# Rank phase of the edge sort shared between two engines with a third PSUM pair, and the accumulator clear and node-feature load rescheduled

A Trainium2 kernel in raw Bass, reviewed for correctness before it was run.

## The reference

~~~python
import numpy as np
import jax
import jax.numpy as jnp
def _softmax(x, axis=-1):
    return jax.nn.softmax(x, axis=axis)
def _gelu(x):
    return jax.nn.gelu(x, approximate=True)
def _silu(x):
    return jax.nn.silu(x)
def _sigmoid(x):
    return jax.nn.sigmoid(x)
def _layernorm(x, axis=-1, eps=1e-05):
    m = jnp.mean(x, axis=axis, keepdims=True)
    v = jnp.var(x, axis=axis, keepdims=True)
    return (x - m) / jnp.sqrt(v + eps)
def _scatter_add(tgt, idx, src, axis=0):
    return tgt.at[idx].add(src)
def _segment_sum(src, seg, n):
    return jax.ops.segment_sum(src, seg, n)
kernel_name = 'mk_gnn_resnorm_d2_gnn_r16_66db2a'
def setup_inputs(seed: int=0):
    np.random.seed(seed)
    _w = jnp.asarray
    def _rec_inputs():
        import jax
        import jax.numpy as jnp
        _gk = jax.random.key(seed)
        x = -0.0003713 + 1 * jax.random.normal(jax.random.fold_in(_gk, 1), (3125, 256), jnp.float32)
        src = jax.random.randint(jax.random.fold_in(_gk, 2), (100000,), 0, 3125, jnp.int32)
        dst = jnp.minimum((3125 * jax.random.uniform(jax.random.fold_in(_gk, 3), (100000,)) ** 2.0).astype(jnp.int32), 49999)
        _o = jnp.argsort(dst, stable=True)
        src = src[_o]
        dst = dst[_o]
        edge_type_4 = jax.random.randint(jax.random.fold_in(_gk, 12), (100000,), 0, 4, jnp.int32)
        return (x, src, dst, edge_type_4)
    x, src, dst, edge_type_4 = _rec_inputs()
    def _L0_gnn_setup():
        import jax, jax.numpy as jnp
        import numpy as np
        N_NODES = 3125
        key = jax.random.key(seed)
        k1, k2, k3 = jax.random.split(key, 3)
        x = jax.random.normal(k1, (N_NODES, 256), dtype=jnp.float32)
        W = jax.random.normal(k2, (256, 256), dtype=jnp.float32) * (1.0 / np.sqrt(256))
        edge_index = jax.random.randint(k3, (2, 100000), 0, N_NODES, dtype=jnp.int64)
        return {'x': x, 'W': W, 'edge_index': edge_index}
    _L0_gnn_all = _L0_gnn_setup()
    _L0_gnn_in = {k: v for k, v in _L0_gnn_all.items() if k in ('W',)}
    del _L0_gnn_all
    def _L1_gnn_setup():
        import jax, jax.numpy as jnp
        import numpy as np
        N_NODES = 3125
        N_EDGES = 50000
        DIM = 256
        DEPTH = 4
        N_REL = 4
        EPS = 1e-05
        def _rgcn_layer(X, W, root, bias, gamma, beta, src, dst, etype, inv_deg):
            h = jnp.einsum('ni,rio->rno', X, W)
            msg = h[etype, src] * inv_deg[:, None]
            agg = jax.ops.segment_sum(msg, dst, num_segments=X.shape[0])
            out = agg + X @ root + bias
            mu = jnp.mean(out, axis=-1, keepdims=True)
            var = jnp.mean(jnp.square(out - mu), axis=-1, keepdims=True)
            out = (out - mu) * jax.lax.rsqrt(var + EPS) * gamma + beta
            out = jax.nn.elu(out)
            return out + X
        key = jax.random.key(seed)
        ks = jax.random.split(key, 8)
        scale = 1.0 / np.sqrt(DIM)
        return {'node_embedding': jax.random.normal(ks[0], (N_NODES, DIM), jnp.float32), 'weights': jax.random.normal(ks[1], (DEPTH, N_REL, DIM, DIM), jnp.float32) * scale, 'roots': jax.random.normal(ks[2], (DEPTH, DIM, DIM), jnp.float32) * scale, 'biases': jax.random.normal(ks[3], (DEPTH, DIM), jnp.float32) * 0.01, 'ln_gamma': jnp.ones((DEPTH, DIM), jnp.float32), 'ln_beta': jnp.zeros((DEPTH, DIM), jnp.float32), 'edge_index': jax.random.randint(ks[4], (2, N_EDGES), 0, N_NODES, jnp.int32), 'edge_type': jax.random.randint(ks[5], (N_EDGES,), 0, N_REL, jnp.int32)}
    _L1_gnn_all = _L1_gnn_setup()
    _L1_gnn_in = {k: v for k, v in _L1_gnn_all.items() if k in ('weights', 'roots', 'biases', 'ln_gamma', 'ln_beta')}
    del _L1_gnn_all
    return {'x': x, 'src': src, 'dst': dst, 'edge_type_4': edge_type_4, 'L0_gnn_W': _L0_gnn_in['W'], 'L1_gnn_weights': _L1_gnn_in['weights'], 'L1_gnn_roots': _L1_gnn_in['roots'], 'L1_gnn_biases': _L1_gnn_in['biases'], 'L1_gnn_ln_gamma': _L1_gnn_in['ln_gamma'], 'L1_gnn_ln_beta': _L1_gnn_in['ln_beta']}
def reference(x, src, dst, edge_type_4, L0_gnn_W, L1_gnn_weights, L1_gnn_roots, L1_gnn_biases, L1_gnn_ln_gamma, L1_gnn_ln_beta):
    import jax
    import jax.numpy as jnp
    def _L0_gnn_ref(x, W, edge_index):
        import jax, jax.numpy as jnp
        import numpy as np
        N_NODES = 3125
        N = x.shape[0]
        src, dst = (edge_index[0], edge_index[1])
        h = x @ W
        deg = jax.ops.segment_sum(jnp.ones_like(dst, dtype=h.dtype), dst, num_segments=N)
        deg_inv_sqrt = jnp.where(deg > 0, jax.lax.rsqrt(jnp.maximum(deg, 1)), 0.0)
        norm = deg_inv_sqrt[src] * deg_inv_sqrt[dst]
        msgs = h[src] * norm[:, None]
        out = jax.ops.segment_sum(msgs, dst, num_segments=N)
        return out
    def _L1_gnn_ref(node_embedding, weights, roots, biases, ln_gamma, ln_beta, edge_index, edge_type):
        import jax, jax.numpy as jnp
        import numpy as np
        N_NODES = 3125
        N_EDGES = 50000
        DIM = 256
        DEPTH = 4
        N_REL = 4
        EPS = 1e-05
        def _rgcn_layer(X, W, root, bias, gamma, beta, src, dst, etype, inv_deg):
            h = jnp.einsum('ni,rio->rno', X, W)
            msg = h[etype, src] * inv_deg[:, None]
            agg = jax.ops.segment_sum(msg, dst, num_segments=X.shape[0])
            out = agg + X @ root + bias
            mu = jnp.mean(out, axis=-1, keepdims=True)
            var = jnp.mean(jnp.square(out - mu), axis=-1, keepdims=True)
            out = (out - mu) * jax.lax.rsqrt(var + EPS) * gamma + beta
            out = jax.nn.elu(out)
            return out + X
        src, dst = (edge_index[0], edge_index[1])
        cnt = jnp.zeros((node_embedding.shape[0], N_REL), node_embedding.dtype)
        cnt = cnt.at[dst, edge_type].add(1.0)
        inv_deg = 1.0 / jnp.maximum(cnt[dst, edge_type], 1.0)
        X = node_embedding
        for l in range(DEPTH):
            X = _rgcn_layer(X, weights[l], roots[l], biases[l], ln_gamma[l], ln_beta[l], src, dst, edge_type, inv_deg)
        return X
    edge_index = jnp.stack([src, dst])
    x = _layernorm(x + _L0_gnn_ref(x, L0_gnn_W, edge_index), axis=-1)
    x = _layernorm(x + _L1_gnn_ref(x, L1_gnn_weights, L1_gnn_roots, L1_gnn_biases, L1_gnn_ln_gamma, L1_gnn_ln_beta, edge_index, edge_type_4), axis=-1)
    return x
_drawn_inputs = setup_inputs
def setup_inputs(seed=0):
    import zlib
    import numpy as np
    out = dict(_drawn_inputs(seed))
    spreads = {'L1_gnn_ln_gamma': (1.0, 0.2), 'L1_gnn_ln_beta': (0.0, 0.1)}
    factors = {'L1_gnn_biases': 8.0}
    for name, (base, spread) in spreads.items():
        noise = np.random.default_rng([zlib.crc32(name.encode()), seed]).standard_normal(out[name].shape)
        drawn = base * np.exp(spread * noise) if base else spread * noise
        out[name] = jnp.asarray(drawn.astype(out[name].dtype))
    for name, factor in factors.items():
        out[name] = (out[name] * factor).astype(out[name].dtype)
    return out
~~~

## The kernel before

This version passed the check below.

Parts that the change does not touch are left out, as marked.

~~~python
import concourse.bass as bass
from concourse import mybir
from contextlib import ExitStack
def build_program(nc, x, src, dst, etype, w0, weights, roots, biases, gammas, betas, out,
                  h0_table, h_tables, inv_dram, x1_dram, placed_dram):
    f32, f16, i32 = mybir.dt.float32, mybir.dt.float16, mybir.dt.int32
    ALU = mybir.AluOpType
    ACT = mybir.ActivationFunctionType
    AXX = mybir.AxisListType.X
    N, D = x.shape
    E = src.shape[0]
    L, R = weights.shape[0], weights.shape[1]
    P = 128
    NW = -(-N // P)
    TAIL = N - (NW - 1) * P
    NPAD = NW * P
    KT = D // P
    EP = 125
    EC = E // EP
    assert EP * EC == E
    KH, H = 2, 3
    K = KH * H
    NDE = E * K // NW
    NT = (E - NDE + NW * (P - 1)) // P
    DT = (NDE + NW * H * (P - 1)) // P
    DT += (NT + DT) % 2
    NTA = NT + DT
    NB = NW * (1 + H)
    ND = NW * H
    HALF = 8
    BODY = 2 * HALF
    MSGS = 16
    RING = MSGS + 4
    WINS = 8
    AW = KH * R * P
    AF = 4
    OH = 4
    HITS = 4
    FB = 22
    FEW = 4
    DA = 5
    NOWHERE = 2 * AW
    assert NOWHERE + AW <= 6 * 512
    done_at = [(j + 1) * NT // NW for j in range(NW)]
    NPS = 4
    SB = 8
    SU = 2 * SB
    SM = 5
    SS = SB - SM
    SR = 2 * SM
    HB = NTA // 2
    WB = NT // 2
    assert HB * 2 == NTA and WB * 2 == NT and HB <= 512 and EC % SU == 0
    CW = 5
    NC = NW // CW
    SLOT = (0, 1, 0, 1, 2)
    CD = CW * D
    EPS = 1e-5
    LOWBITS = 9
    LOW = 1 << LOWBITS
    placed_dram = nc.dram_tensor("placed_rows", (P * NTA, 2), f32, kind="Internal").ap()
    count_dram = nc.dram_tensor("count_blocks", (ND, P, AW), f32, kind="Internal").ap()
    ctx = ExitStack()
    with ctx:
        def sb(name, shape, dt=f32):
            return ctx.enter_context(nc.sbuf_tensor(name, shape, dt))
        def sem(name):
            return ctx.enter_context(nc.semaphore(name))
# ... lines 69 to 81 left out
        X = sb("X", [P, NW * D])
# ... lines 83 to 89 left out
        EM = 32
# ... lines 91 to 122 left out
        TURNS = (R - 1) * D // 4
        assert DT <= 2 * TURNS and TURNS % FEW == 0
        slots = [msg[:, k, :] for k in range(MSGS)] + [hout[:, CW - 1, k * D:(k + 1) * D]
                                                       for k in range(RING - MSGS)]
        y_win, e_win, x_win = (hout[:, 3, k * D:(k + 1) * D] for k in range(3))
        at = [0]
        def tmp(cols, dt=f32):
            a = arena[0:EP, at[0]:at[0] + cols]
            at[0] += cols
            return a if dt is f32 else a.bitcast(dt)
        src_i, dst_i, typ_i = tmp(EC, i32), tmp(EC, i32), tmp(EC, i32)
        t1_i, t2_i = tmp(EC, i32), tmp(EC, i32)
        hits = (src_i.bitcast(f16)[:, 0:EC], src_i.bitcast(f16)[:, EC:2 * EC],
                tmp(EC // 2, f16), tmp(EC // 2, f16))
        runs = (dst_i.bitcast(f32), t2_i.bitcast(f32), tmp(EC))
        one_row = typ_i.bitcast(f32)
        in_col, upto_col = runs[0][0:NB, :], runs[1][0:NB, :]
        first_i = in_col.bitcast(i32)
        first_hi, first_lo = (runs[2][0:NB, k * EC // 2:(k + 1) * EC // 2].bitcast(f16)
                              for k in range(2))
        HC = EC // 2
        in_halves = (lambda a: a.rearrange("p (h c) -> p h c", h=2))
        EX = EC + SB
        d_hi, record, pos = tmp(EC // 2, f16), tmp(2 * EC), tmp(EC)
        record = record.rearrange("p (c v) -> p c v", v=2)
        val_a, val_b = record[:, :, 0], record[:, :, 1]
        row = pos.bitcast(i32)
        d_lo, rel_win, pos_hi, pos_lo = tmp(EX), tmp(EX), tmp(EC), tmp(EX)
        rw_flat = tmp(SU * R * NW // 2, f16)
        s_hi, d_place = rw_flat[:, 0:EC], rw_flat[:, EC:2 * EC]
        rw_hot = rw_flat.rearrange("p (b s n) -> p b s n", b=2, s=SB)
        assert at[0] <= 12800
        tile_hot = (arena[0:EP, 0:SR * NTA // 2].bitcast(f16)
                    .rearrange("p (s n) -> p s n", s=SR))
        assert SR * NTA // 2 <= 5 * EC + EC // 2 + EC
        cells = emat[0:EP, :, :].rearrange("p a b -> p (a b)").bitcast(f16)
        batch = SB * P
        lane_hot, node_hot = (cells[:, k * 2 * batch:(k + 1) * 2 * batch]
                              .rearrange("p (b s n) -> p b s n", b=2, s=SB) for k in range(2))
        slot_a, slot_b = (cells[:, 4 * batch + k * SR * P:4 * batch + (k + 1) * SR * P]
                          .rearrange("p (s n) -> p s n", s=SR) for k in range(2))
        assert 4 * batch + 2 * SR * P <= 2 * EM * P
        flat = emat[:, :, :].rearrange("p a b -> p (a b)")
        placed = flat[:, 0:2 * NTA].rearrange("p (t v) -> p t v", v=2)
        assert 2 * NTA + NT + DT <= EM * P
        win_ge = flat[0:NW, 2 * NTA:2 * NTA + NT]
        begun_ge = flat[0:ND, 2 * NTA + NT:2 * NTA + NT + DT]
        a_i, b_i, c_i, e_i = (msg[:, 4 * k:4 * k + 4, :].rearrange("p a b -> p (a b)")[:, 0:NTA]
                              .bitcast(i32) for k in range(4))
        pairs = [flat[:, k * (P * R + P * KH) // 2:(k + 1) * (P * R + P * KH) // 2].bitcast(f16)
                 for k in range(OH)]
        key_hot = [v[:, 0:P * R] for v in pairs]
# ... lines 175 to 207 left out
        order_step = sb("order_step", [P, NW])
        leaving = sb("leaving", [EP, 2 * SS, 2])
        pick = small(NW, NW, slot=2)
        order_col = sb("order_col", [NW, 1])
        first_col = sb("first_col", [NW, 1])
        t_start = small(P, NB, slot=2)
        t_first = sb("t_first", [P, NW])
        pair_a, pair_b = (msg[:, 4 * k:4 * k + 3, :].rearrange("p a b -> p (a b)")[:, 0:NW * NW]
                          .rearrange("p (w v) -> p w v", w=NW) for k in range(2))
        cnt = sb("cnt", [P, R * NW])
        inv = sb("inv", [P, R * NW])
        inv_t = sb("inv_t", [R * NW, P])
        deg = sb("deg", [P, NW])
        deg1 = sb("deg1", [P, NW])
        deg_s = sb("deg_s", [P, NW])
        psum = ctx.enter_context(nc.psum_tensor("psum", [P, 8 * 512], f32))
        banks = [psum[:, i * 512:(i + 1) * 512] for i in range(8)]
        assert 2 * AW <= 6 * 512 and EC // 2 <= 512
        col_ps = psum[:, 6 * 512:8 * 512].rearrange("p (h c) -> p h c", h=2)[:, :, 0:EC // 2]
        rank_ps = [psum[:, s * 1024:(s + 1) * 1024].rearrange("p (h c) -> p h c", h=2)
                   [:, :, 0:EC // 2] for s in range(2)]
        dense_ps = banks[4:6]
        agg_ps = banks[0:NPS]
        xt_ps = banks[0:2]
        even_ps, odd_ps = banks[6], banks[7]
        win_t_ps, root_ps, win_ps = even_ps, odd_ps, (odd_ps, even_ps)
        w0_ps = (banks[2], banks[3], banks[4])
        sa_ps, sb_ps, cnt_ps, misc_ps, inv_ps = banks[0:2], banks[2:4], banks[4], banks[5], banks[6]
        s_edges = sem("s_edges")
        s_x = sem("s_x")
        s_w0 = sem("s_w0")
        s_w = sem("s_w")
        s_root = sem("s_root")
        s_gb = sem("s_gb")
        s_const = sem("s_const")
        s_pool = sem("s_pool")
# ... lines 244 to 269 left out
        s_apart = sem("s_apart")
        s_h0 = sem("s_h0")
        s_lane = sem("s_lane")
        s_ab = sem("s_ab")
# ... lines 274 to 279 left out
        s_var = sem("s_var")
        s_wsd = sem("s_wsd")
        s_xn = sem("s_xn")
        s_xc = sem("s_xc")
        s_tw = sem("s_tw")
        s_xe = sem("s_xe")
        s_hm = sem("s_hm")
        s_half = sem("s_half")
        s_half_out = sem("s_half_out")
        s_ev = sem("s_ev")
        s_hs = sem("s_hs")
        s_fin = sem("s_fin")
        s_fsd = sem("s_fsd")
        s_rank = sem("s_rank")
        s_hit = sem("s_hit")
        s_counted = sem("s_counted")
        s_wcol = sem("s_wcol")
        s_wmm = sem("s_wmm")
        s_clear = sem("s_clear")
        s_cleared = sem("s_cleared")
        s_rows = sem("s_rows")
        s_scat = [sem(f"s_scat{b}") for b in range(2)]
        s_back = sem("s_back")
        s_win = sem("s_win")
        s_decoded = sem("s_decoded")
        s_sparse = sem("s_sparse")
        s_oh = sem("s_oh")
        s_built = sem("s_built")
        s_free = sem("s_free")
        s_weight = sem("s_weight")
        s_stored = [sem(f"s_stored{h}") for h in range(2)]
# ... lines 311 to 317 left out
        MM0 = BODY
        ACC0 = NPS
        BUF = 2
        SORT0 = SU
        ONE0 = 1
        NFIRST, NSTEP, NFIN = 3, 5, 5
# ... lines 324 to 330 left out
        def dense_tile(j, i):
            d = done_at[j - 1] if j else 0
            return d + 1 + i * 16 // (K * R) if j else 14 + i * 7 // (K * R)
        def put(work, t, step):
            work.setdefault(t, []).append(step)
        def run(work, t):
            for step in work.get(t, ()):
                step()
        def apart(eng):
            eng.sem_inc(s_apart, 1)
        @block.sync
        def _(sp):
            for lst, at_ in ((src, src_i), (dst, dst_i), (etype, typ_i)):
                sp.dma_start(at_, lst.rearrange("(p t) -> p t", p=EP)).then_inc(s_edges, 16)
            xv = X[:, :].rearrange("p (w d) -> p w d", w=NW)
            sp.dma_start(xv[:, 0:NW - 1, :],
                         x[0:(NW - 1) * P, :].rearrange("(w p) d -> p w d", p=P)).then_inc(s_x, 16)
            sp.wait_ge(s_xpad, 1)
            sp.dma_start(xv[0:TAIL, NW - 1, :], x[(NW - 1) * P:N, :]).then_inc(s_x, 16)
            sp.dma_start(w0_sb[:, :, :], w0.rearrange("(k p) o -> p k o", p=P)).then_inc(s_w0, 16)
            placed_rows = placed_dram.rearrange("(p t) v -> p t v", p=P)
            sp.wait_ge(s_clear, 1)
            sp.dma_start(placed_rows, placed).then_inc(s_cleared, 16)
            def load_weights(l):
                for k in range(KT):
                    sp.dma_start(w_sb[:, k, :, :],
                                 weights[bass.ds(l, 1), :, k * P:(k + 1) * P, :]
                                 .rearrange("l r p o -> p (l r) o")).then_inc(s_w, 16)
            def load_root(l):
                sp.dma_start(root_sb[:, :, :],
                             roots[bass.ds(l, 1), :, :].rearrange("l (k p) o -> p (l k) o", p=P)
                             ).then_inc(s_root, 16)
                sp.dma_start(bias_sb[:, :], biases[bass.ds(l, 1), :]).then_inc(s_root, 16)
            def load_affine(l):
                for v, to in ((gammas, gamma_sb), (betas, beta_sb)):
                    sp.dma_start(to[:, :], v[bass.ds(l, 1), :].to_broadcast([P, D])
                                 ).then_inc(s_gb, 16)
            load_weights(0)
# ... lines 369 to 373 left out
            for b in range(2):
                sp.wait_ge(s_scat[b], EC // SU * (16 * SS))
            sp.wait_ge(s_sorted, 1)
            sp.dma_start(placed, placed_rows).then_inc(s_back, 16)
            with sp.Fori(0, NC) as c:
                for j in range(CW):
                    sp.wait_ge(s_h0, c * CW + (j + 1))
                    sp.dma_start(h0_view[bass.ds(c * CW + j, 1), :, :]
                                 .rearrange("w p o -> (w p) o"),
                                 hout[:, j, 0:D]).then_inc(s_hw[j], 16)
            sp.wait_ge(s_inv_s, 1)
            sp.dma_start(inv_dram[:, :], inv_t[:, :]).then_inc(s_inv_w, 16)
            sp.wait_ge(s_inv_w, 16)
            sp.dma_start(inv_b, inv_dram.rearrange("(a r) d -> a (r d)", a=1)
                         .to_broadcast([P, R * NPAD])).then_inc(s_inv_b, 16)
            def load_cache(q):
                for i in range(K):
# ... lines 391 to 461 left out
        def _(pool):
            pool.memset(X[:, (NW - 1) * D:NW * D], 0.0).then_inc(s_xpad, 1)
            pool.iota(iota[:, :], [[1, R * P]], base=0, channel_multiplier=0,
                      allow_small_or_imprecise_dtypes=True)
# ... lines 466 to 469 left out
            pool.memset(ones[:, :], 1.0)
            pool.memset(before[:, :], 1.0).then_inc(s_pool, 1)
            pool.memset(ident[:, :], 0.0).then_inc(s_pool, 1)
            pool.wait_ge(s_pool, 1)
            pool.affine_select(out=before[:, :], in_=before[:, :], compare_op=ALU.is_gt, fill=0.0,
                               base=0, pattern=[[1, EP]], channel_multiplier=-1)
            pool.wait_ge(s_pool, 2)
            pool.affine_select(out=ident[:, :], in_=ident[:, :], compare_op=ALU.not_equal,
                               fill=1.0, base=0, pattern=[[-1, P]], channel_multiplier=1
                               ).then_inc(s_const, 1)
            pool.memset(flat[:, 0:2 * NTA], 0.0).then_inc(s_clear, 1)
            pool.wait_ge(s_cleared, 16)
            with pool.Fori(0, EC // SU) as i:
                for b in range(2):
                    pool.wait_ge(s_rows, i * 2 + (b + 1))
                    apart(pool)
                    for m in range(SS):
                        n = b * SS + m
                        pool.indirect_dma_start(
                            out=placed_dram[:, :],
                            out_offset=bass.IndirectOffsetOnAxis(ap=idx[0:EP, n:n + 1], axis=0),
                            in_=leaving[:, n, :],
                            in_offset=None).then_inc(s_scat[b], 16)
            def gather(q, table, rows):
                if q == 0:
                    pool.wait_ge(s_sparse, 1)
                    for j in range(CW):
                        pool.wait_ge(s_hw[j], 16 * NC)
                else:
                    pool.wait_ge(s_hs, (q * NW + ONE0) * 16)
                for t in range(NT):
                    n = q * NT + t
                    if n >= RING:
                        pool.wait_ge(s_mm, MM0 + n + 1 - RING)
                    pool.indirect_dma_start(
                        out=slots[n % RING], out_offset=None, in_=table[:, :],
                        in_offset=bass.IndirectOffsetOnAxis(ap=rows[:, t:t + 1], axis=0)
                    ).then_inc(s_msg[n % RING], 16)
            pool.wait_ge(s_h0, NW)
            pool.memset(acc, 0.0).then_inc(s_acc, ACC0)
            gather(0, h0_table, g_src)
            for q in range(1, L + 1):
                gather(q, h_tables[q % 2], g_rel)
        @block.tensor
        def _(pe):
            pe.wait_ge(s_const, 1)
            pe.sem_inc(s_hmm, BUF)
            def transpose_window(w):
                c, j = divmod(w, CW)
                pe.wait_ge(s_xt, w + (BUF if j == 0 else BUF - 1))
                for k in range(KT):
                    tp = pe.transpose(xt_ps[j % 2][:, k * P:(k + 1) * P],
                                      X[:, w * D + k * P:w * D + (k + 1) * P], ident[:, :])
                tp.then_inc(s_tp, 1)
            def multiply_window(w):
                s = SLOT[w % CW]
                pe.wait_ge(s_xt, w + BUF + 1)
                pe.wait_ge(s_hev, w + BUF - 1)
# ... lines 528 to 531 left out
            def column_counts(w, n, first):
                k = first + w
                pe.wait_ge(s_hit, k + 1)
                for h in range(2):
                    mm = pe.matmul(col_ps[0:n, h, :], one_col[:, NB - 1 - w:NB - 1 - w + n],
# ... lines 537 to 556 left out
                pe.wait_ge(s_w0, 16)
                transpose_window(0)
                for w in range(NW // 2):
                    first_product(w)
                dense_sums()
                for w in range(NB):
                    column_counts(w, NB, NW)
                    if w % 8 == 7:
                        first_product(NW // 2 + w // 8)
                for w in range(NW // 2 + NB // 8, NW):
                    first_product(w)
                pe.wait_ge(s_tot, 3)
                to_all_rows(NB, 128)
            def rank(w):
                k = NW + NB + w
                to = rank_ps[w % 2]
                pe.wait_ge(s_hit, k + 1)
                if w > 1:
                    pe.wait_ge(s_rank, w - 1)
                for h in range(2):
                    pe.matmul(to[0:EP, h, :], before16, in_halves(hits[k % HITS])[:, h, :],
                              start=True, stop=False)
                    pe.matmul(to[0:EP, h, :], ident512[:, w:w + 1].to_broadcast([NB, EP]),
                              in_halves(first_hi)[:, h, :], start=False, stop=False)
                    mm = pe.matmul(to[0:EP, h, :], ident16[:, w:w + 1].to_broadcast([NB, EP]),
                                   in_halves(first_lo)[:, h, :], start=False, stop=True)
                mm.then_inc(s_counted, 1)
            def window_transposed(q, n):
                pe.wait_ge(s_xn, n + 1)
                pe.wait_ge(s_ev, n + ONE0)
                for k in range(KT):
                    tp = pe.transpose(win_t_ps[:, k * P:(k + 1) * P],
                                      x_win[:, k * P:(k + 1) * P], ident[:, :])
                tp.then_inc(s_tw, 1)
            def window_product(q, n, h, k):
                if h == 0 and k == 0:
                    pe.wait_ge(s_xe, n + (ONE0 + 1))
                    pe.wait_ge(s_w, (q + 1) * (16 * KT))
# ... lines 595 to 639 left out
            def aggregate(q):
# ... lines 641 to 648 left out
                for t in range(NT):
# ... lines 650 to 652 left out
                    pe.wait_ge(s_msg[n % RING], (n // RING + 1) * 16)
                    pe.wait_ge(s_acc, ACC0 + n + 1 - NPS)
                    pe.matmul(agg_ps[n % NPS][:, 0:D], emat[:, n % BODY, :], slots[n % RING],
                              start=True, stop=True).then_inc(s_mm, 1)
# ... lines 657 to 660 left out
            count_edges()
            pe.wait_ge(s_wcol, 1)
            for half in range(2):
                pe.matmul(banks[6 + half][0:1, 0:WB], order_col[:, :],
                          win_ge[:, half * WB:(half + 1) * WB], start=True, stop=True)
            pe.matmul(misc_ps[0:1, 0:DT], ones[0:ND, 0:1], begun_ge, start=True, stop=True
                      ).then_inc(s_wmm, 1)
            pe.wait_ge(s_hev, BUF + NW)
            for w in range(NB):
                rank(w)
            pe.wait_ge(s_rank, NB)
            sums = [(sa_ps[0], HB), (sa_ps[1], HB), (sb_ps[0], HB), (sb_ps[1], HB),
                    (cnt_ps, R * NW)]
# ... lines 674 to 743 left out
        def _(act):
# ... lines 745 to 752 left out
            def copy_transpose(c, j):
                act.wait_ge(s_tp, c * CW + (j + 1))
                act.wait_ge(s_hmm, c * CW + (BUF + j - 1))
                act.copy(xt[:, SLOT[j % CW], :], xt_ps[j % CW % 2][:, 0:D]).then_inc(s_xt, 1)
            def copy_chunk(c, last=False):
                for j in range(CW):
                    if not (last and j == CW - 1):
                        copy_transpose(c, j + 1)
                    act.wait_ge(s_hmm, c * CW + (BUF + j + 1))
                    act.copy(cols(acc, c * CD + j * D, D), w0_ps[SLOT[j]][:, 0:D]
                             ).then_inc(s_hev, 1)
# ... lines 764 to 775 left out
            def window_features(n, v):
                act.wait_ge(s_xn, n + 1)
                act.copy(cols(X, v * D, D), x_win).then_inc(s_xc, 1)
            def window_transposed(n):
                act.wait_ge(s_tw, n + 1)
                act.copy(xt[:, 0, :], win_t_ps[:, 0:D]).then_inc(s_xe, 1)
            def window_half_out(n, h):
                act.wait_ge(s_half, 2 * n + h + 1)
# ... lines 784 to 787 left out
            def window_root_out(n, v):
                act.wait_ge(s_hm, n + 1)
                act.copy(cols(acc, v * D, D), root_ps[:, 0:D]).then_inc(s_ev, 1)
            def final_sd(j):
                act.wait_ge(s_fin, j * NFIN + 4)
                act.activation(wsd[:, :], wmv[:, 1:2], ACT.Sqrt, bias=eps_col[:, :]
                               ).then_inc(s_fsd, 1)
            def flush_counts():
                for b in range(ND):
# ... lines 797 to 802 left out
                    else:
                        act.wait_ge(s_built, DT)
                    if b >= 2:
                        act.wait_ge(s_stored[b % 2], b // 2 * (16 * KH))
# ... lines 807 to 837 left out
            def serve_first():
# ... lines 839 to 844 left out
                for j in range(NW):
# ... lines 846 to 849 left out
                    for h in range(2):
                        put(work, NT + BODY + 4 if j == NW - 2 else at0 + 18 + 2 * h,
                            lambda j=j, h=h: window_half_out(j, h))
                    put(work, NT + BODY + 4 if j == NW - 2 else at0 + 25,
                        lambda j=j: window_root_out(j, number[j]))
                for t0 in range(0, NT, HALF):
# ... lines 856 to 858 left out
                    for i, t in enumerate(tiles):
                        a = act.activation(square[:, i * P:(i + 1) * P], iota[:, 0:P],
                                           ACT.Square, bias=neg_node[:, t:t + 1])
                    a.then_inc(s_sq, 1)
                    act.wait_ge(s_sq, t0 // HALF + 1)
                    for i, t in enumerate(tiles):
                        run(work, t)
                        if t >= BODY:
                            act.wait_ge(s_mm, MM0 + t + 1 - BODY)
                        act.activation(emat[:, t % BODY, :], square[:, i * P:(i + 1) * P],
                                       ACT.Relu, bias=ones[:, 0:1], scale=-1.0).then_inc(s_em, 1)
                for late in sorted(work):
                    if late >= NT:
                        run(work, late)
            copy_transpose(0, 0)
            with act.Fori(0, NC - 1) as c:
                copy_chunk(c)
            copy_chunk(NC - 1, last=True)
            act.wait_ge(s_lane, 1)
            def edge_values(i, again):
                for b in range(2):
                    if again:
                        act.wait_ge(s_scat[b], i * (16 * SS))
                    act.copy(idx[0:EP, b * SS:(b + 1) * SS],
                             row[:, bass.ds(i * SU + (b * SB + SM), SS)])
                    act.copy(leaving[:, b * SS:(b + 1) * SS, :],
                             record[:, bass.ds(i * SU + (b * SB + SM), SS), :]
                             ).then_inc(s_rows, 1)
                    act.wait_ge(s_lane, i * 2 + (b + 2))
                    for m in range(SM):
                        k, n = b * SB + m, b * SM + m
                        act.wait_ge(s_sort_mm, i * SU + (SORT0 + k + 1 - SU))
                        for slot, val in ((slot_a, val_a), (slot_b, val_b)):
                            a = act.activation(slot[:, n, :], lane_hot[:, b, m, :], ACT.Copy,
                                               scale=val[:, bass.ds(i * SU + k, 1)])
                        a.then_inc(s_ab, 1)
            edge_values(0, False)
            with act.Fori(1, EC // SU) as i:
                edge_values(i, True)
            act.wait_ge(s_deg, 1)
            act.activation(deg_s[:, :], deg1[:, :], ACT.Sqrt).then_inc(s_degs, 1)
            act.wait_ge(s_dis, 1)
            def scale_rows(c, reused):
                for j in range(CW):
                    if reused:
                        act.wait_ge(s_hw[j], c * 16)
                    act.activation(hout[:, j, 0:D], cols(acc, c * CD + j * D, D), ACT.Copy,
                                   scale=cols(dis, c * CW + j, 1)).then_inc(s_h0, 1)
            scale_rows(0, False)
            with act.Fori(1, NC) as c:
                scale_rows(c, True)
            act.wait_ge(s_decoded, 1)
            for j in range(CW):
                act.wait_ge(s_hw[j], 16 * NC)
            flush_counts()
            serve_first()
            for q in range(1, L):
                serve_messages(q)
            serve_messages(L, last=True)
        @block.vector
        def _(dve):
            steps = [0]
            def done(ins, more=0):
                steps[0] += 1
                ins.then_inc(s_dve, 1)
                dve.wait_ge(s_dve, more + steps[0])
            dve.wait_ge(s_edges, 48)
            dve.wait_ge(s_const, 1)
            done(dve.tensor_scalar(t2_i, src_i, 7, None, ALU.arith_shift_right))
            dve.tensor_copy(s_hi, t2_i)
            done(dve.tensor_scalar(t1_i, dst_i, 7, None, ALU.arith_shift_right))
            dve.tensor_copy(d_hi, t1_i)
            done(dve.scalar_tensor_tensor(rel_win[:, 0:EC], typ_i, float(NW), t1_i,
                                          ALU.mult, ALU.add))
            done(dve.tensor_scalar(t1_i, dst_i, P - 1, None, ALU.bitwise_and))
# ... lines 934 to 953 left out
            def counted_columns(of, n, first):
                for w in range(n):
                    k = first + w
                    if k >= HITS:
                        dve.wait_ge(s_counted, k + 1 - HITS)
                    hit_row(of, w, k).then_inc(s_hit, 1)
                dve.wait_ge(s_counted, first + n)
                for h in range(2):
# ... lines 962 to 1055 left out
                                        ALU.mult, ALU.add))
            done(dve.tensor_tensor(upto_col, upto_col, in_col, ALU.subtract))
            done(dve.tensor_copy(first_i, upto_col))
            done(dve.tensor_scalar(upto_col.bitcast(i32), first_i, LOWBITS, None,
                                   ALU.arith_shift_right))
            done(dve.tensor_copy(first_hi, upto_col.bitcast(i32)))
            done(dve.tensor_scalar(upto_col.bitcast(i32), first_i, LOW - 1, None,
                                   ALU.bitwise_and))
            done(dve.tensor_copy(first_lo, upto_col.bitcast(i32)))
            done(dve.tensor_tensor(pick[:, :], ident[0:NW, 0:NW], order_step[0:NW, :], ALU.mult))
            done(dve.tensor_reduce(order_col[:, :], pick[:, :], AXX, ALU.add))
            done(dve.tensor_tensor(pick[:, :], ident[0:NW, 0:NW], t_first[0:NW, :], ALU.mult))
            done(dve.tensor_reduce(first_col[:, :], pick[:, :], AXX, ALU.add))
            dve.tensor_scalar(win_ge, iota16[0:NW, 0:NT], first_col[:, :], None, ALU.is_ge
                              ).then_inc(s_wcol, 1)
            for w in range(2):
                hit_row(d_hi, w, NW + NB + w).then_inc(s_hit, 1)
            for w in range(NB):
                k = NW + NB + w
                if w + 2 < NB:
                    if w > 1:
                        dve.wait_ge(s_rank, w - 1)
                    hit_row(d_hi, w + 2, k + 2).then_inc(s_hit, 1)
                if w:
                    dve.wait_ge(s_rank, w)
                dve.wait_ge(s_counted, k + 1)
                dve.copy_predicated(in_halves(pos), in_halves(hits[k % HITS]
                                                              .bitcast(mybir.dt.int16)),
                                    rank_ps[w % 2][0:EP, :, :]).then_inc(s_rank, 1)
            dve.wait_ge(s_rank, NB)
            done(dve.tensor_copy(t1_i, pos))
            done(dve.tensor_scalar(t2_i, t1_i, 7, None, ALU.arith_shift_right))
            done(dve.tensor_copy(pos_hi, t2_i))
            done(dve.tensor_scalar(t2_i, t1_i, P - 1, None, ALU.bitwise_and))
            done(dve.tensor_copy(pos_lo[:, 0:EC], t2_i))
            dve.scalar_tensor_tensor(row, pos_lo[:, 0:EC], float(NTA), pos_hi, ALU.mult, ALU.add
                                     ).then_inc(s_lane, 1)
            dve.wait_ge(s_wmm, 1)
            for half in range(2):
                dve.tensor_copy(win_i[:, half * WB:(half + 1) * WB],
                                banks[6 + half][0:1, 0:WB])
            done(dve.tensor_copy(after_i, misc_ps[0:1, 0:DT]))
            done(dve.memset(is_new[:, 0:1], 0))
            done(dve.tensor_tensor(is_new[:, 1:DT], after_i[:, 1:DT], after_i[:, 0:DT - 1],
                                   ALU.subtract))
            done(dve.tensor_copy(after_of, after_i))
            done(dve.tensor_scalar(set_of, after_i, 1, None, ALU.bitwise_and))
            done(dve.tensor_scalar(set_of, set_of, float(-AW), float(AW), ALU.mult, ALU.add))
            done(dve.scalar_tensor_tensor(open_of, set_of, float(-NOWHERE), is_new, ALU.add,
                                          ALU.mult))
            done(dve.tensor_scalar(shut_of, set_of, -1.0, float(AW - NOWHERE), ALU.mult, ALU.add))
            done(dve.tensor_tensor(shut_of, shut_of, is_new, ALU.mult))
            done(dve.tensor_scalar(open_of, open_of, float(NOWHERE), None, ALU.add))
            done(dve.tensor_scalar(shut_of, shut_of, float(NOWHERE), None, ALU.add))
            done(dve.tensor_copy(turns[0], turns_i[:, 0:4 * TURNS]))
            dve.tensor_copy(turns[1][:, 0:4 * (DT - TURNS)], turns_i[:, 4 * TURNS:4 * DT]
                            ).then_inc(s_win, 1)
            dve.wait_ge(s_cleared, 16)
            def spread(v, t, n, s=SB):
                return (v[:, bass.ds(t, s)].rearrange("p (s n) -> p s n", n=1)
                        .to_broadcast([EP, s, n]))
            def lanes(n, s=SB):
                return (iota16[0:EP, 0:n].rearrange("p (s n) -> p s n", s=1)
                        .to_broadcast([EP, s, n]))
            def lane_part(b, t):
                dve.tensor_tensor(lane_hot[:, b, 0:SM, :], lanes(P, SM),
# ... lines 1122 to 1232 left out
            def add_tiles(q, work):
                for t in range(NT):
# ... lines 1235 to 1240 left out
                    w = wins[t % WINS]
                    dve.wait_ge(s_acc, ACC0 + n)
                    if q == 0:
                        if t not in early:
# ... lines 1245 to 1248 left out
                    a = cols(acc, w * D, D)
                    dve.tensor_tensor(a, a, agg_ps[n % NPS][:, 0:D], ALU.add).then_inc(s_acc, 1)
                    if t + 1 in work:
                        work[t + 1]()
# ... lines 1253 to 1255 left out
            def first_work(n, v):
                def after(i):
                    dve.wait_ge(s_first, n * NFIRST + i)
                def scaled():
                    dve.wait_ge(s_acc, ACC0 + done_at[n])
                    dve.wait_ge(s_xc, n + ONE0)
                    dve.scalar_tensor_tensor(y_win, cols(acc, v * D, D), cols(dis, v, 1),
# ... lines 1263 to 1279 left out
            def window_work(q, j, v):
# ... lines 1281 to 1288 left out
                def partial():
                    dve.wait_ge(s_acc, ACC0 + q * NT + done_at[j])
                    step(dve.bn_stats(var_in, a))
                def variance():
# ... lines 1293 to 1298 left out
                def centre():
                    dve.wait_ge(s_gb, q * 32)
                    dve.wait_ge(s_var, n + 1)
                    step(dve.scalar_tensor_tensor(y_win, a, mean_, gamma_sb[:, :],
                                                  ALU.subtract, ALU.mult))
                def scale():
                    after(3)
                    step(dve.scalar_tensor_tensor(y_win, y_win, wrstd[:, :], beta_sb[:, :],
# ... lines 1307 to 1349 left out
            def dense_added(q, j):
                n, v = q * NW + j, window_at(mybir.EngineType.DVE, j)
                a = cols(acc, v * D, D)
                dve.wait_ge(s_used, (n + 1) * K)
                dve.wait_ge(s_acc, ACC0 + q * NT + done_at[j] - DA)
                if q == 0:
                    dve.tensor_tensor(a, a, dense_ps[0][:, 0:D], ALU.add).then_inc(s_dense, 1)
                else:
                    for r in range(R):
                        if r:
                            dve.wait_ge(s_dstep, (n - NW) * (R - 1) + r)
                        s = dve.scalar_tensor_tensor(
                            a, dense_ps[r // 2][:, r % 2 * D:(r % 2 + 1) * D],
                            cols(inv, v + r * NW, 1), a, ALU.mult, ALU.add)
                        s.then_inc(s_dstep if r < R - 1 else s_dense, 1)
                dve.wait_ge(s_dense, n + 1)
            def window_steps(q):
# ... lines 1367 to 1387 left out
_INS = ['x', 'src', 'dst', 'edge_type_4', 'L0_gnn_W', 'L1_gnn_weights', 'L1_gnn_roots',
        'L1_gnn_biases', 'L1_gnn_ln_gamma', 'L1_gnn_ln_beta']
def kernel(**inputs):
# ... lines 1391 to 1396 left out
    for name in _INS:
        a = _np.ascontiguousarray(inputs[name])
        arrays[f"in_{name}_dram"] = a
        args.append(nc.dram_tensor(f"in_{name}_dram", a.shape, mybir.dt.from_np(a.dtype),
# ... lines 1401 to 1404 left out
    out = nc.dram_tensor("out_0_dram", (n, d), f32, kind="ExternalOutput").ap()
    h0_table = nc.dram_tensor("h0_table", (rows, d), f32, kind="Internal").ap()
    h_tables = [nc.dram_tensor(f"h_table{i}", (r * rows, d), f32, kind="Internal").ap()
                for i in range(2)]
    inv_dram = nc.dram_tensor("inv_dram", (r * rows // 128, 128), f32, kind="Internal").ap()
    x1_dram = nc.dram_tensor("x1_dram", (rows, d), f32, kind="Internal").ap()
    tiles = (inputs['src'].shape[0] + (rows // 128) * 127) // 128
    placed = nc.dram_tensor("placed_dram", (128 * tiles, 2), f32, kind="Internal").ap()
# ... lines 1413 to 1416 left out
~~~

## The change

The rank loop of the edge sort is bound by the Vector engine, which builds every one-hot row and also merges every result. The change gives the odd rows to the Scalar engine, built as Relu(1 - (w - d)^2), and adds a third pair of PSUM banks so the Tensor engine can run further ahead. The window and turn counts leave PSUM before the loop so that banks 6 and 7 are free for it. The accumulator clear moves from GpSimd to the Scalar engine, and the feature load now waits for the edge lists to land.

~~~diff
--- before.py
+++ after.py
@@ -144,8 +144,9 @@
         in_halves = (lambda a: a.rearrange("p (h c) -> p h c", h=2))
         EX = EC + SB
         d_hi, record, pos = tmp(EC // 2, f16), tmp(2 * EC), tmp(EC)
         record = record.rearrange("p (c v) -> p c v", v=2)
+        away = hout[0:EP, CW - 1, D:D + EC // 2].bitcast(f16)
         val_a, val_b = record[:, :, 0], record[:, :, 1]
         row = pos.bitcast(i32)
         d_lo, rel_win, pos_hi, pos_lo = tmp(EX), tmp(EX), tmp(EC), tmp(EX)
         rw_flat = tmp(SU * R * NW // 2, f16)
@@ -224,9 +225,9 @@
         banks = [psum[:, i * 512:(i + 1) * 512] for i in range(8)]
         assert 2 * AW <= 6 * 512 and EC // 2 <= 512
         col_ps = psum[:, 6 * 512:8 * 512].rearrange("p (h c) -> p h c", h=2)[:, :, 0:EC // 2]
         rank_ps = [psum[:, s * 1024:(s + 1) * 1024].rearrange("p (h c) -> p h c", h=2)
-                   [:, :, 0:EC // 2] for s in range(2)]
+                   [:, :, 0:EC // 2] for s in (0, 1, 3)]
         dense_ps = banks[4:6]
         agg_ps = banks[0:NPS]
         xt_ps = banks[0:2]
         even_ps, odd_ps = banks[6], banks[7]
@@ -291,8 +292,11 @@
         s_fin = sem("s_fin")
         s_fsd = sem("s_fsd")
         s_rank = sem("s_rank")
         s_hit = sem("s_hit")
+        s_away = sem("s_away")
+        s_hit_act = sem("s_hit_act")
+        s_taken = sem("s_taken")
         s_counted = sem("s_counted")
         s_wcol = sem("s_wcol")
         s_wmm = sem("s_wmm")
         s_clear = sem("s_clear")
@@ -342,8 +346,9 @@
         def _(sp):
             for lst, at_ in ((src, src_i), (dst, dst_i), (etype, typ_i)):
                 sp.dma_start(at_, lst.rearrange("(p t) -> p t", p=EP)).then_inc(s_edges, 16)
             xv = X[:, :].rearrange("p (w d) -> p w d", w=NW)
+            sp.wait_ge(s_edges, 48)
             sp.dma_start(xv[:, 0:NW - 1, :],
                          x[0:(NW - 1) * P, :].rearrange("(w p) d -> p w d", p=P)).then_inc(s_x, 16)
             sp.wait_ge(s_xpad, 1)
             sp.dma_start(xv[0:TAIL, NW - 1, :], x[(NW - 1) * P:N, :]).then_inc(s_x, 16)
@@ -504,10 +509,8 @@
                     pool.indirect_dma_start(
                         out=slots[n % RING], out_offset=None, in_=table[:, :],
                         in_offset=bass.IndirectOffsetOnAxis(ap=rows[:, t:t + 1], axis=0)
                     ).then_inc(s_msg[n % RING], 16)
-            pool.wait_ge(s_h0, NW)
-            pool.memset(acc, 0.0).then_inc(s_acc, ACC0)
             gather(0, h0_table, g_src)
             for q in range(1, L + 1):
                 gather(q, h_tables[q % 2], g_rel)
         @block.tensor
@@ -568,12 +571,17 @@
                 pe.wait_ge(s_tot, 3)
                 to_all_rows(NB, 128)
             def rank(w):
                 k = NW + NB + w
-                to = rank_ps[w % 2]
-                pe.wait_ge(s_hit, k + 1)
-                if w > 1:
-                    pe.wait_ge(s_rank, w - 1)
+                to = rank_ps[w % 3]
+                if w % 2:
+                    pe.wait_ge(s_hit_act, w // 2 + 1)
+                else:
+                    pe.wait_ge(s_hit, NW + NB + w // 2 + 1)
+                if w == 2:
+                    pe.wait_ge(s_taken, 1)
+                if w > 2:
+                    pe.wait_ge(s_rank, w - 2)
                 for h in range(2):
                     pe.matmul(to[0:EP, h, :], before16, in_halves(hits[k % HITS])[:, h, :],
                               start=True, stop=False)
                     pe.matmul(to[0:EP, h, :], ident512[:, w:w + 1].to_broadcast([NB, EP]),
@@ -873,8 +881,17 @@
             copy_transpose(0, 0)
             with act.Fori(0, NC - 1) as c:
                 copy_chunk(c)
             copy_chunk(NC - 1, last=True)
+            act.wait_ge(s_wcol, 1)
+            for w in range(1, NB, 2):
+                if w > 3:
+                    act.wait_ge(s_rank, w - 3)
+                act.activation(away, d_hi, ACT.Square, bias=iota[0:EP, w:w + 1], scale=-1.0
+                               ).then_inc(s_away, 1)
+                act.wait_ge(s_away, w // 2 + 1)
+                act.activation(hits[(NW + NB + w) % HITS], away, ACT.Relu, bias=ones[0:EP, 0:1],
+                               scale=-1.0).then_inc(s_hit_act, 1)
             act.wait_ge(s_lane, 1)
             def edge_values(i, again):
                 for b in range(2):
                     if again:
@@ -906,8 +923,12 @@
                                    scale=cols(dis, c * CW + j, 1)).then_inc(s_h0, 1)
             scale_rows(0, False)
             with act.Fori(1, NC) as c:
                 scale_rows(c, True)
+            act.wait_ge(s_h0, NW)
+            act.copy(acc.rearrange("p (w d) -> p w d", w=NW),
+                     zeros16[:, 0:D].rearrange("p (o d) -> p o d", o=1)
+                     .to_broadcast([P, NW, D])).then_inc(s_acc, ACC0)
             act.wait_ge(s_decoded, 1)
             for j in range(CW):
                 act.wait_ge(s_hw[j], 16 * NC)
             flush_counts()
@@ -1067,35 +1088,34 @@
             done(dve.tensor_tensor(pick[:, :], ident[0:NW, 0:NW], t_first[0:NW, :], ALU.mult))
             done(dve.tensor_reduce(first_col[:, :], pick[:, :], AXX, ALU.add))
             dve.tensor_scalar(win_ge, iota16[0:NW, 0:NT], first_col[:, :], None, ALU.is_ge
                               ).then_inc(s_wcol, 1)
-            for w in range(2):
+            for w in range(0, 4, 2):
                 hit_row(d_hi, w, NW + NB + w).then_inc(s_hit, 1)
+            dve.wait_ge(s_wmm, 1)
+            for half in range(2):
+                dve.tensor_copy(win_i[:, half * WB:(half + 1) * WB],
+                                banks[6 + half][0:1, 0:WB])
+            dve.tensor_copy(after_i, misc_ps[0:1, 0:DT]).then_inc(s_taken, 1)
             for w in range(NB):
                 k = NW + NB + w
-                if w + 2 < NB:
-                    if w > 1:
-                        dve.wait_ge(s_rank, w - 1)
+                if w > 1 and w % 2 == 0 and w + 2 < NB:
+                    dve.wait_ge(s_rank, w - 1)
                     hit_row(d_hi, w + 2, k + 2).then_inc(s_hit, 1)
                 if w:
                     dve.wait_ge(s_rank, w)
                 dve.wait_ge(s_counted, k + 1)
                 dve.copy_predicated(in_halves(pos), in_halves(hits[k % HITS]
                                                               .bitcast(mybir.dt.int16)),
-                                    rank_ps[w % 2][0:EP, :, :]).then_inc(s_rank, 1)
+                                    rank_ps[w % 3][0:EP, :, :]).then_inc(s_rank, 1)
             dve.wait_ge(s_rank, NB)
             done(dve.tensor_copy(t1_i, pos))
             done(dve.tensor_scalar(t2_i, t1_i, 7, None, ALU.arith_shift_right))
             done(dve.tensor_copy(pos_hi, t2_i))
             done(dve.tensor_scalar(t2_i, t1_i, P - 1, None, ALU.bitwise_and))
             done(dve.tensor_copy(pos_lo[:, 0:EC], t2_i))
             dve.scalar_tensor_tensor(row, pos_lo[:, 0:EC], float(NTA), pos_hi, ALU.mult, ALU.add
                                      ).then_inc(s_lane, 1)
-            dve.wait_ge(s_wmm, 1)
-            for half in range(2):
-                dve.tensor_copy(win_i[:, half * WB:(half + 1) * WB],
-                                banks[6 + half][0:1, 0:WB])
-            done(dve.tensor_copy(after_i, misc_ps[0:1, 0:DT]))
             done(dve.memset(is_new[:, 0:1], 0))
             done(dve.tensor_tensor(is_new[:, 1:DT], after_i[:, 1:DT], after_i[:, 0:DT - 1],
                                    ALU.subtract))
             done(dve.tensor_copy(after_of, after_i))
~~~

## The check

The check is the build for the chip, then a run in the instruction-level simulator with its race detector on. The run must end, and the outputs must be finite and agree with the reference within bounds. The ways it can end:

A. it passes
B. a data race: two accesses to the same memory (SBUF, PSUM or DRAM) that nothing orders, a PSUM bank conflict among them
C. a semaphore race: a wait that different increments can meet, or an increment or clear that is not ordered with a wait and can change what the wait sees
D. deadlock or hang: instructions wait on each other for ever, whether the build finds the cycle, the simulator stops, or the run times out
E. NaN or inf turns up in an output or on the way
F. wrong values: finite, but they differ from the reference by more than the check allows
G. a read of memory that was never written or still holds another tile's data, or an access out of bounds
H. the build refuses the kernel: no space, an operand or instruction that the hardware rules do not allow, or a check of the builder such as low-precision accumulation
I. the chip stops the program with an error

## The review, before the run

Constants used: NW=25, NB=100, EC=800, HITS=4, NT=618, ACC0=NPS=4. Rank `w` has `k = 125 + w` and uses `hits[(1+w) % 4]`.

**`away`, the least trusted place.** One buffer serves all 50 odd rows.
- The read-after-write is closed by `act.wait_ge(s_away, w // 2 + 1)`.
- The next `Square` overwrites `away` while the previous `Relu` (row `w-2`) may still be reading it. `act.wait_ge(s_rank, w - 3)` proves only rows up to `w-4`, and `w=3` has no wait at all.
- Only ScalarE program order protects this write-after-read. ScalarE is a strict FIFO that streams its operands, and the Trainium skill's VectorE page reports stale data for a same-engine read after write, not for this direction.
- It passes unless the detector demands a completion wait here too. The added `act.wait_ge(s_h0, NW)` before ACT overwrites `acc` shows such a wait used elsewhere.

**`away` placement.** It covers `hout[0:EP, 4, 256:656]`. The h0 rows use columns 0:256. Ring slots 17 and 18 share its bytes, but gather 0 waits for `s_hw[j]` at `16 * NC`, after the later ACT `scale_rows`. Aliases in omitted lines cannot be excluded.

**`hits` reuse.** ACT row `w` reuses the buffer of `w-4`; `s_rank >= w-3` means that merge has finished, and the merge itself waited for PE. For w=1 and 3, `s_wcol` follows DVE's wait for all 125 column counts. DVE writes row `w+2` over `w-2` after `s_rank >= w-1`.

**Counts.** DVE makes rows 0 and 2 up front, then 4 to 98 at w=2 to 96, so `s_hit` reaches 125+50. PE waits for `NW + NB + w // 2 + 1` on even rows. `s_hit_act` reaches 50, and PE waits for `w // 2 + 1` on odd rows. No wait exceeds its supply, and no cycle appears: DVE(w) needs PE(w), which needs rows made two merges earlier.

**PSUM.** `rank_ps` is banks 0–1, 2–3 and 6–7. Reuse at `w` waits for `s_rank >= w-2`, which is the merge of `w-3`, so PE and DVE hold different pairs. Banks 6 and 7 first hold the window counts. DVE reads them after `s_wmm`, and the last copy raises `s_taken`, which PE awaits at w=2. In-order completion covers the two earlier copies. Bank 5 is not a rank target. Later `sums` wait for `s_rank` at NB.

**Early `win_i` and `after_i`.** `after_i` lost its `done`, but many completed DVE steps precede its read, and `steps` is a Python count that stays consistent. Both now live across the rank loop and the writes of `t1_i`, `t2_i`, `pos_hi` and `pos_lo`. Their storage is not shown; an alias would give wrong values.

**Numerics.** `d_hi` holds integer classes below 100, so the largest square is 9801. Rounding in f16 cannot turn a nonzero square into zero. `Relu(1 - square)` is exactly 1 or 0, and 1.0 viewed as int16 is nonzero for `copy_predicated`. Only a negative zero would break the mask; equality at distance one gives +0, and clamped negatives should give +0. `iota[0:EP, w:w+1]` holds w, and `s_const` reaches ACT through DVE's `s_wcol`.

**Accumulator clear.** `act.wait_ge(s_h0, NW)` covers 25 increments. The copy adds 4 to `s_acc`; PE's first tile waits for 1 and DVE's first add for 4, so DVE increments stay behind it. Pool loses its own `s_h0` wait, but `s_hw` implies it. The broadcast shape [128, 25, 256] is legal if `zeros16` has 128 partitions and at least 256 initialised columns, which cannot be seen.

**SP.** `sp.wait_ge(s_edges, 48)` follows its three own loads of 16 each, so it cannot block.

The hazards across engines close by waits; the `away` reuse rests on ScalarE order.

A 62%, B 21%, C 1%, D 2%, E 1%, F 7%, G 2%, H 3%, I 1%

Forecast: A

## The result

The version failed with a data race.

~~~text
RaceCondition: Single-core race (core 0)
WRITE(hout) without proper synchronization with prior op READ(hout) which is Activation instruction #52, but this WRITE is only synchronized with Activation instructions through #51.
Prior Instruction I-46035 : ACT Activation wait:S[s_away]>=1 out=[dt.float16@arena_set+8000:[[38400, 125], [1, 800]]] in=[dt.float16@hout_set+8704:[[10240, 125], [1, 800]], dt.float32@ones_set:[[128, 125], [1, 1]], -1, 0] func=ActivationFunctionType.Relu  update:S[s_hit_act]++1
Current Instruction I-46036 : ACT Activation out=[dt.float16@hout_set+8704:[[10240, 125], [1, 800]]] in=[dt.float16@arena_set+11200:[[38400, 125], [1, 800]], dt.float32@iota_set+3:[[512, 125], [1, 1]], -1, 0] func=ActivationFunctionType.Square  update:S[s_away]++1
~~~

## The repair

A later version passed the same check. Against the failing version:

~~~diff
--- before.py
+++ after.py
@@ -880,18 +880,20 @@
                         run(work, late)
             copy_transpose(0, 0)
             with act.Fori(0, NC - 1) as c:
                 copy_chunk(c)
             copy_chunk(NC - 1, last=True)
             act.wait_ge(s_wcol, 1)
             for w in range(1, NB, 2):
                 if w > 3:
                     act.wait_ge(s_rank, w - 3)
+                if w > 1:
+                    act.wait_ge(s_hit_act, w // 2)
                 act.activation(away, d_hi, ACT.Square, bias=iota[0:EP, w:w + 1], scale=-1.0
                                ).then_inc(s_away, 1)
                 act.wait_ge(s_away, w // 2 + 1)
                 act.activation(hits[(NW + NB + w) % HITS], away, ACT.Relu, bias=ones[0:EP, 0:1],
                                scale=-1.0).then_inc(s_hit_act, 1)
             act.wait_ge(s_lane, 1)
             def edge_values(i, again):
                 for b in range(2):
                     if again:
~~~

## Why

**The fault.** One scratch row, `away`, serves all 50 odd rows, and nothing shows that it has been read before it is written again. These lines of the ACT loop make the fault:

`act.activation(away, d_hi, ACT.Square, bias=iota[0:EP, w:w + 1], scale=-1.0`

`act.activation(hits[(NW + NB + w) % HITS], away, ACT.Relu, bias=ones[0:EP, 0:1],`

Each trip writes `away` with `Square`, waits for that write, and reads it with `Relu`. The next trip's `Square` writes `away` again.

**Which trips the message names.**
- The prior instruction waits `S[s_away]>=1`. The code waits for `w // 2 + 1`, so this is `Relu` at w=1. Its output at arena offset 8000 in f16 fits: row 1 uses `hits[126 % 4]`, which is `hits[2]`, allocated after five `tmp(EC)` of 800 f32 columns.
- The current instruction has its bias at `iota_set+3`, so it is `Square` at w=3.
- ACT runs 25 transposed copies and 25 `acc` copies before the loop. `Square` at w=1 is then #51 and `Relu` #52, provided the left-out ACT lines add none.

`Relu` at w=1 waited on `s_away`, so ACT had observed #51. At w=3 the test `if w > 3` is false, so no wait stands between #52 and the new write. The read of `away` by #52 is unproven, hence "only synchronized with Activation instructions through #51".

**Later trips are no better.** At w=5 the wait is `s_rank >= 2`. That proves the merge of row 1, hence its product, hence `Relu` at w=1. The previous reader is `Relu` at w=3. In general `act.wait_ge(s_rank, w - 3)` reaches back to row `w-4`, while `away` is reused after two rows. That wait protects the `hits` buffers that ACT reuses, not the single `away`. The run stopped at the first report, so that the later trips would be reported too is arithmetic, not run.

**The repair.** Two lines remove it:

`if w > 1:`

`act.wait_ge(s_hit_act, w // 2)`

Only `Relu` increments `s_hit_act` in the shown code, once per odd row. Before row `w` there have been `w // 2` of them: 1 at w=3, 2 at w=5, 49 at w=99. The wait therefore asks for every earlier `Relu`, the last included. This is a true ordering, because the increment rides on the reading instruction itself. It cannot block for ever, since those `Relu` instructions do not depend on the coming `Square`.

The repair changes nothing else. The third `rank_ps` pair, `s_taken`, the `s_hit` and `s_hit_act` counts, the early `win_i` and `after_i` copies, the moved accumulator clear and `sp.wait_ge(s_edges, 48)` stand as they were in the version that passed, so they have nothing to do with the fault.

**Not run.** Two alternating `away` rows should also do, because the existing `s_rank` wait already proves the `Relu` of row `w-4`. Whether there is free space for a second row is not shown.

**Not settled.** The report does not tell whether any value would have come out wrong.

## On a chip

Harm on a chip is doubtful but not excluded. The Trainium skill (ScalarE: Activation LUTs) says back-to-back ACTIVATEs overlap by about 93 ns, so the two can be in flight together; yet ACT is strict FIFO with one SBUF read port, which suggests that `Square` writes behind the reads of `Relu`. That is an inference: nothing shown measures a same-engine write after read on ScalarE.

## The review in hindsight

The review found the exact place and the exact trip: "`w=3` has no wait at all", and `s_rank` "proves only rows up to `w-4`". It named the cause but forecast A, with B at 21%.

"Only ScalarE program order protects this write-after-read" was right. The step that went wrong is the conclusion, "It passes unless the detector demands a completion wait here too." Program order was accepted as enough, on the ground that the known stale reads concern read after write.

The code already pointed to the answer. In the same change, `act.wait_ge(s_h0, NW)` stands before ACT overwrites `acc`. In the shown lines only ACT's own `scale_rows` raises `s_h0`, on the instructions that read `acc`. That wait orders an ACT write after ACT reads, which is the same hazard. The review cited it as a wait "used elsewhere" and did not draw the conclusion.

The DVE part agrees: near its start, `t1_i` is overwritten after a `done` on its last shown reader. With two such waits in view and none on `away`, B should have led.

## What to carry to other kernels

When one engine writes a scratch buffer and reads it back in a loop, count two waits: one for the read after the write, and one before the next trip's write that proves the reader's completion. In this run the race detector did not take the program order of one engine for the second. When a wait is meant to cover several buffers, compare its reach with each buffer's reuse distance: a wait that reaches four rows back does not protect a buffer reused after two.
